# Attention slot softmax: the shift and the row sums move from VectorE to ScalarE, reading the turned scores from PSUM

A Trainium2 kernel in raw Bass, reviewed for correctness before it was run.

## The reference

~~~python
import numpy as np
import jax
import jax.numpy as jnp
def _softmax(x, axis=-1):
    return jax.nn.softmax(x, axis=axis)
def _gelu(x):
    return jax.nn.gelu(x, approximate=True)
def _silu(x):
    return jax.nn.silu(x)
def _sigmoid(x):
    return jax.nn.sigmoid(x)
def _layernorm(x, axis=-1, eps=1e-05):
    m = jnp.mean(x, axis=axis, keepdims=True)
    v = jnp.var(x, axis=axis, keepdims=True)
    return (x - m) / jnp.sqrt(v + eps)
def _scatter_add(tgt, idx, src, axis=0):
    return tgt.at[idx].add(src)
def _segment_sum(src, seg, n):
    return jax.ops.segment_sum(src, seg, n)
kernel_name = 'mk_macaron_d1_jaxref_r4_27bbfe'
def setup_inputs(seed: int=0):
    np.random.seed(seed)
    _w = jnp.asarray
    def _L0_attn_setup():
        import jax, jax.numpy as jnp
        import numpy as np
        B, T, D = (1, 512, 512)
        H, DK, DV, M = (16, 64, 128, 64)
        KEY_DIM, VALUE_DIM = (H * DK, H * DV)
        EPS = 1e-05
        CLAMP_MIN, CLAMP_MAX = (-32.0, 32.0)
        XAVIER_GAIN = 2.0 ** (-2.5)
        def _chunk_abc(q, k, v, s):
            scale = q.shape[-1] ** (-0.5)
            z = jax.lax.cumlogsumexp(s, axis=2)
            g = jnp.exp(jnp.concatenate([z[:, :, :1], z[:, :, :-1]], axis=2) - z)
            p = jnp.exp(s - z)
            tfirst = lambda x: jnp.moveaxis(x, 2, 0)
            qT, kT, vT, pT, gT = map(tfirst, (q * scale, k, v, p, g))
            b, h = (q.shape[0], q.shape[1])
            hk0 = jnp.zeros((b, h, q.shape[-1], s.shape[-1]), q.dtype)
            def step_k(hk, x):
                q_t, k_t, p_t, g_t = x
                hk = hk * g_t[:, :, None, :] + k_t[..., None] * p_t[:, :, None, :]
                return (hk, jnp.einsum('bhk,bhkm->bhm', q_t, hk))
            _, okT = jax.lax.scan(step_k, hk0, (qT, kT, pT, gT))
            pvT = jax.nn.softmax(okT, axis=-1)
            hv0 = jnp.zeros((b, h, s.shape[-1], v.shape[-1]), q.dtype)
            def step_v(hv, x):
                pv_t, v_t, p_t, g_t = x
                hv = hv * g_t[..., None] + p_t[..., None] * v_t[:, :, None, :]
                return (hv, jnp.einsum('bhm,bhmv->bhv', pv_t, hv))
            _, ovT = jax.lax.scan(step_v, hv0, (pvT, vT, pT, gT))
            return jnp.moveaxis(ovT, 0, 2)
        key = jax.random.key(seed)
        ks = jax.random.split(key, 8)
        def w(k, fan_in, fan_out):
            std = XAVIER_GAIN * np.sqrt(2.0 / (fan_in + fan_out))
            return jax.random.normal(k, (fan_in, fan_out), jnp.float32) * std
        return {'hidden_states': jax.random.normal(ks[0], (B, T, D), jnp.float32), 'Wq': w(ks[1], D, KEY_DIM), 'Wk': w(ks[2], D, KEY_DIM), 'Wv': w(ks[3], D, VALUE_DIM), 'Wg': w(ks[4], D, VALUE_DIM), 'Ws': w(ks[5], D, H * M), 'Wo': w(ks[6], VALUE_DIM, D), 'g_norm_weight': jnp.ones((DV,), jnp.float32)}
    _L0_attn_in = _L0_attn_setup()
    def _L0_ffn_setup():
        import jax, jax.numpy as jnp
        import numpy as np
        DIM = 512
        HIDDEN = 2048
        NUM_EXPERTS = 2
        BATCH, SEQ = (4, 256)
        key = jax.random.key(seed)
        k1, k2, k3, k4 = jax.random.split(key, 4)
        x = jax.random.normal(k1, (BATCH, SEQ, DIM), dtype=jnp.float32)
        w_router = jax.random.normal(k2, (NUM_EXPERTS, DIM), dtype=jnp.float32) * (1.0 / np.sqrt(DIM))
        w_fc = jax.random.normal(k3, (NUM_EXPERTS, HIDDEN, DIM), dtype=jnp.float32) * (1.0 / np.sqrt(DIM))
        w_proj = jax.random.normal(k4, (NUM_EXPERTS, DIM, HIDDEN), dtype=jnp.float32) * (1.0 / np.sqrt(HIDDEN))
        return {'x': x, 'w_router': w_router, 'w_fc': w_fc, 'w_proj': w_proj}
    _L0_ffn_in = _L0_ffn_setup()
    _d = {'L0_attn_hidden_states': _L0_attn_in['hidden_states'], 'L0_attn_Wq': _L0_attn_in['Wq'], 'L0_attn_Wk': _L0_attn_in['Wk'], 'L0_attn_Wv': _L0_attn_in['Wv'], 'L0_attn_Wg': _L0_attn_in['Wg'], 'L0_attn_Ws': _L0_attn_in['Ws'], 'L0_attn_Wo': _L0_attn_in['Wo'], 'L0_attn_g_norm_weight': _L0_attn_in['g_norm_weight'], 'L0_ffn_w_router': _L0_ffn_in['w_router'], 'L0_ffn_w_fc': _L0_ffn_in['w_fc'], 'L0_ffn_w_proj': _L0_ffn_in['w_proj']}
    _x0 = _d['L0_attn_hidden_states']
    _d['L0_attn_hidden_states'] = jax.random.normal(jax.random.fold_in(jax.random.key(seed), 1), (2, 1024, 512), dtype=_x0.dtype)
    del _x0
    return _d
def reference(L0_attn_hidden_states, L0_attn_Wq, L0_attn_Wk, L0_attn_Wv, L0_attn_Wg, L0_attn_Ws, L0_attn_Wo, L0_attn_g_norm_weight, L0_ffn_w_router, L0_ffn_w_fc, L0_ffn_w_proj):
    def _L0_attn_ref(hidden_states, Wq, Wk, Wv, Wg, Ws, Wo, g_norm_weight):
        import jax, jax.numpy as jnp
        import numpy as np
        B, T, D = (1, 512, 512)
        H, DK, DV, M = (16, 64, 128, 64)
        KEY_DIM, VALUE_DIM = (H * DK, H * DV)
        EPS = 1e-05
        CLAMP_MIN, CLAMP_MAX = (-32.0, 32.0)
        XAVIER_GAIN = 2.0 ** (-2.5)
        def _chunk_abc(q, k, v, s):
            scale = q.shape[-1] ** (-0.5)
            z = jax.lax.cumlogsumexp(s, axis=2)
            g = jnp.exp(jnp.concatenate([z[:, :, :1], z[:, :, :-1]], axis=2) - z)
            p = jnp.exp(s - z)
            tfirst = lambda x: jnp.moveaxis(x, 2, 0)
            qT, kT, vT, pT, gT = map(tfirst, (q * scale, k, v, p, g))
            b, h = (q.shape[0], q.shape[1])
            hk0 = jnp.zeros((b, h, q.shape[-1], s.shape[-1]), q.dtype)
            def step_k(hk, x):
                q_t, k_t, p_t, g_t = x
                hk = hk * g_t[:, :, None, :] + k_t[..., None] * p_t[:, :, None, :]
                return (hk, jnp.einsum('bhk,bhkm->bhm', q_t, hk))
            _, okT = jax.lax.scan(step_k, hk0, (qT, kT, pT, gT))
            pvT = jax.nn.softmax(okT, axis=-1)
            hv0 = jnp.zeros((b, h, s.shape[-1], v.shape[-1]), q.dtype)
            def step_v(hv, x):
                pv_t, v_t, p_t, g_t = x
                hv = hv * g_t[..., None] + p_t[..., None] * v_t[:, :, None, :]
                return (hv, jnp.einsum('bhm,bhmv->bhv', pv_t, hv))
            _, ovT = jax.lax.scan(step_v, hv0, (pvT, vT, pT, gT))
            return jnp.moveaxis(ovT, 0, 2)
        b, t, _ = hidden_states.shape
        to_heads = lambda x, d: jnp.transpose(x.reshape(b, t, H, d), (0, 2, 1, 3))
        q = to_heads(hidden_states @ Wq, DK)
        k = to_heads(hidden_states @ Wk, DK)
        v = to_heads(hidden_states @ Wv, DV)
        s = jnp.clip(to_heads(hidden_states @ Ws, M), CLAMP_MIN, CLAMP_MAX)
        o = jnp.transpose(_chunk_abc(q, k, v, s), (0, 2, 1, 3))
        g = (hidden_states @ Wg).reshape(b, t, H, DV)
        o = o * jax.lax.rsqrt(jnp.mean(jnp.square(o), axis=-1, keepdims=True) + EPS) * g_norm_weight
        o = o * (g * jax.nn.sigmoid(g))
        return o.reshape(b, t, VALUE_DIM) @ Wo
    def _L0_ffn_ref(x, w_router, w_fc, w_proj):
        import jax, jax.numpy as jnp
        import numpy as np
        DIM = 512
        HIDDEN = 2048
        NUM_EXPERTS = 2
        BATCH, SEQ = (4, 256)
        bsz, seq, dim = x.shape
        num_experts = w_router.shape[0]
        x_flat = x.reshape(-1, dim)
        logits = x_flat @ w_router.T
        probs = jax.nn.softmax(logits, axis=-1)
        top_idx = jnp.argmax(probs, axis=-1)
        top_weight = jnp.take_along_axis(probs, top_idx[:, None], axis=1)[:, 0]
        h = jnp.einsum('nd,ehd->enh', x_flat, w_fc)
        a = jnp.square(jnp.where(h >= 0, h, 0.5 * h))
        expert_out = jnp.einsum('enh,edh->end', a, w_proj)
        mask = (top_idx[None, :] == jnp.arange(num_experts)[:, None]).astype(x.dtype)
        out = jnp.einsum('end,en->nd', expert_out, mask * top_weight[None, :])
        return out.reshape(bsz, seq, dim)
    x = L0_attn_hidden_states
    x = x + 0.5 * _L0_ffn_ref(_layernorm(x, axis=-1), L0_ffn_w_router, L0_ffn_w_fc, L0_ffn_w_proj)
    x = x + _L0_attn_ref(_layernorm(x, axis=-1), L0_attn_Wq, L0_attn_Wk, L0_attn_Wv, L0_attn_Wg, L0_attn_Ws, L0_attn_Wo, L0_attn_g_norm_weight)
    x = x + 0.5 * _L0_ffn_ref(_layernorm(x, axis=-1), L0_ffn_w_router, L0_ffn_w_fc, L0_ffn_w_proj)
    return x
_drawn_inputs = setup_inputs
def setup_inputs(seed=0):
    import zlib
    import numpy as np
    out = dict(_drawn_inputs(seed))
    spreads = {'L0_attn_g_norm_weight': (1.0, 0.6)}
    factors = {'L0_attn_Wq': 64.0,
     'L0_attn_Wk': 64.0,
     'L0_attn_Wv': 2.853,
     'L0_attn_Wg': 2.726,
     'L0_attn_Ws': 33.692}
    for name, (base, spread) in spreads.items():
        noise = np.random.default_rng([zlib.crc32(name.encode()), seed]).standard_normal(out[name].shape)
        drawn = base * np.exp(spread * noise) if base else spread * noise
        out[name] = jnp.asarray(drawn.astype(out[name].dtype))
    for name, factor in factors.items():
        out[name] = (out[name] * factor).astype(out[name].dtype)
    return out
~~~

## The kernel before

This version passed the check below.

Parts that the change does not touch are left out, as marked.

~~~python
from contextlib import ExitStack
import concourse.bass as bass
from concourse import mybir
F32 = mybir.dt.float32
F32R = mybir.dt.float32r
I32 = mybir.dt.int32
ALU = mybir.AluOpType
ACT = mybir.ActivationFunctionType
AX = mybir.AxisListType
P = 128
BATCH, SEQ, D = 2, 1024, 512
TOK = BATCH * SEQ
TILES = TOK // P
KC = D // P
EPS = 1e-5
EXPERTS, HIDDEN = 2, 2048
HT = HIDDEN // P
GROUP = 512
GROUPS = TOK // GROUP
SLOTS = GROUPS + 1
BLOCK = GROUP // 2
BLOCKS = TOK // BLOCK
GT = GROUP // P
RT = 4
RING = 4
GATHERS = 6
AHEAD = 2
assert HT % RING == 0 and HT == TILES and TILES == RT * GT
HEADS, DK, DV, M = 16, 64, 128, 64
PAIRS = HEADS // 2
CHUNK = P
UNIT = 512
UC = UNIT // CHUNK
UNITS = TOK // UNIT
HALVES = SEQ // UNIT
CLAMP = 32.0
QKS = KC * 3 * P
VG = KC * 4 * P
WO = 2 * D
PIECE = 1024
PIECES = [(0, QKS // 2), (QKS // 2, QKS // 2), (QKS, PIECE), (QKS + PIECE, PIECE), (QKS + VG, WO)]
def phase_constants(nc, top):
    c = {}
    c["ident"] = top.enter_context(nc.sbuf_tensor("ident", [P, P], F32))
    c["causal"] = top.enter_context(nc.sbuf_tensor("causal", [P, P], F32))
    c["ones"] = top.enter_context(nc.sbuf_tensor("ones", [P, P], F32))
    c["later"] = top.enter_context(nc.sbuf_tensor("later", [P, P], F32))
    c["minus_half"] = top.enter_context(nc.sbuf_tensor("minus_half", [P, TILES], F32))
    const_set = top.enter_context(nc.semaphore("const_set"))
    const_done = top.enter_context(nc.semaphore("const_done"))
# ... lines 51 to 78 left out
def phase_feed_forward(nc, top, tag, c, x_in, router, wff, watt, xres, norms, r, aw, half_weight, gather_row, slot_table, sorted_rows, slot_rows,
                       loaded=None, sorted_marks=None, y_out=None):
    with ExitStack() as ctx:
        sb = lambda n, s, d=F32: ctx.enter_context(nc.sbuf_tensor(tag + n, s, d))
        sem = lambda n: top.enter_context(nc.semaphore(tag + n))
# ... lines 84 to 124 left out
        ps_y = [ctx.enter_context(nc.psum_tensor(f"{tag}ff_ps_y{t}", [P, D], F32)) for t in range(GT)]
        ps_h = [ctx.enter_context(nc.psum_tensor(f"{tag}ff_ps_h{t}", [P, GROUP], F32)) for t in range(2)]
        ps_x = [ctx.enter_context(nc.psum_tensor(f"{tag}ff_ps_x{t}", [P, GROUP], F32)) for t in range(2)]
# ... lines 128 to 339 left out
        def _(dve):
# ... lines 341 to 383 left out
            place_step(steps[-1])
            dve.scalar_tensor_tensor(out=mag[:], in0=gap[:], scalar=-1.0, in1=gap[:], op0=ALU.mult, op1=ALU.max).then_inc(mag_done, 1)
            step(dve.tensor_scalar(border[:, 0:1], cum[:, TILES - 1:TILES], -1.0, float(TOK), ALU.mult, ALU.add))
            dve.tensor_scalar(blocks[:], slot[:], float(BLOCK), border[:, 0:1], ALU.mult, ALU.is_lt)
# ... lines 388 to 410 left out
            if y_out is not None:
                dve.tensor_copy(marks[:, :, 0], tok[:])
                step(dve.tensor_tensor(marks[:, :, 1], half_weight[:], inside[:], ALU.mult))
                dve.tensor_tensor(half_weight[:], half_weight[:], marks[:, :, 1], ALU.subtract).then_inc(marks_ready, 1)
            def split_w(j, t):
                dve.wait_ge(w_hi_done, j * HT + t + 1 + RING)
                dve.tensor_tensor(w_lo[:, t % RING, :], stage[:, t % RING, :], w_hi[:, t % RING, :].bitcast(F32),
                                  ALU.subtract).then_inc(w_lo_done, 1)
            def split_x(j, width, k0, k1):
                for k in range(k0, k1):
                    dve.wait_ge(x_hi_done, j * KC + k + 1)
                    dve.tensor_tensor(xT_lo[:, k, 0:width], ps_x[k % 2][:, 0:width], xT_hi[:, k, 0:width].bitcast(F32),
                                      ALU.subtract).then_inc(x_lo_done, 1)
            dve.sem_inc(w_lo_done, RING)
            dve.sem_inc(y_dve, 1)
# ... lines 426 to 430 left out
            def add_row(i):
                dve.wait_ge(loaded[i % GATHERS], loaded_before[i % GATHERS] + 16 * (i // GATHERS + 1))
                dve.scalar_tensor_tensor(out=xres[:, i, :], in0=ring[i % GATHERS], scalar=half_weight[:, i:i + 1],
                                         in1=xres[:, i, :], op0=ALU.mult, op1=ALU.add).then_inc(added, 1)
            def slot_body(j, width, after):
                finishes = y_out is not None and not after
# ... lines 437 to 439 left out
                for t in range(HT):
                    if t == 0:
                        split_w(j, AHEAD)
                    dve.wait_ge(square_done, j * HT + t + 3)
                    dve.tensor_scalar(factor[:, t % 2, 0:width], ps_h[t % 2][:, 0:width], 0.0, 0.25, ALU.is_ge, ALU.max).then_inc(factor_done, 1)
                    dve.wait_ge(factor_done, j * HT + t + 3)
                    dve.tensor_tensor(a[:, t % 2, 0:width], square[:, t % 2, 0:width], factor[:, t % 2, 0:width], ALU.mult).then_inc(a_done, 1)
# ... lines 447 to 455 left out
                    dve.tensor_tensor(a_lo[:, t % RING, 0:width], a[:, t % 2, 0:width], a_hi[:, t % RING, 0:width].bitcast(F32),
                                      ALU.subtract).then_inc(a_lo_done, 1)
                    if after and t + AHEAD >= HT:
                        split_w(j, t + AHEAD)
                if after:
                    split_x(j + 1, after, 2, KC)
                if finishes:
                    dve.wait_ge(back_loaded, 16 * (BLOCK // P))
                    dve.wait_ge(down_done, j * HT + HT + RING)
                    for i in range(BLOCK // P):
                        dve.scalar_tensor_tensor(out=y[:, i, :], in0=ps_y[i][:, :], scalar=late[:, i, 1:2], in1=y[:, i, :],
                                                 op0=ALU.mult, op1=ALU.add).then_inc(back_added, 1)
                    return
                dve.wait_ge(y_free, j + 1)
# ... lines 470 to 526 left out
HK_STEPS = [UC if k % HALVES == 0 else UC - 1 for k in range(UNITS)]
HK_AT = [sum(HK_STEPS[:k]) for k in range(UNITS + 1)]
def phase_attention(nc, top, c, watt, gnorm, slot_rows, gather_row, half_weight, xres, norms, routing, loaded, sorted_rows, aw):
    with ExitStack() as ctx:
        sb = lambda n, s, d=F32: ctx.enter_context(nc.sbuf_tensor(n, s, d))
        sem = lambda n: top.enter_context(nc.semaphore(n))
# ... lines 533 to 535 left out
        gn = sb("at_gn", [DV, 1])
        qT = sb("at_qT", [P, 2, UNIT])
        kT = sb("at_kT", [P, UNIT])
        eT = sb("at_eT", [P, 2, UNIT])
        zT = sb("at_zT", [P, UNIT])
        zlast = sb("at_zlast", [P, 1])
        v = sb("at_v", [P, 2, UC, 2 * DV])
        gate = sb("at_gate", [P, 2, UC, 2 * DV])
        en = sb("at_en", [P, UC, P])
        kn = sb("at_kn", [P, UC, P])
        rzT = sb("at_rzT", [P, UNIT])
        am = sb("at_am", [P, 2, UC, P])
        hk = sb("at_hk", [P, UC, P])
        hv = sb("at_hv", [P, UC, DV])
        okT = sb("at_okT", [P, UNIT])
        ok = sb("at_ok", [P, UC, P])
        pv = sb("at_pv", [P, UC, P])
        pT = sb("at_pT", [P, UNIT])
        u = sb("at_u", [P, 2, UC, DV])
        uT_hi = sb("at_uT_hi", [P, 2, 2, 2 * P], F32R)
        uT_lo = sb("at_uT_lo", [P, 2, 2, 2 * P], F32R)
        highest = sb("at_highest", [P, 2 * UC])
        den = sb("at_den", [P, 2 * UC])
        ss = sb("at_ss", [P, 2 * UC])
        ms = sb("at_ms", [P, 2 * UC])
        coef = sb("at_coef", [P, 2 * UC])
        PJ = [ctx.enter_context(nc.psum_tensor(f"at_pj{b}", [P, 512], F32)) for b in range(2)]
        R = [ctx.enter_context(nc.psum_tensor(f"at_r{b}", [P, 512], F32)) for b in range(6)]
        ring = [x[:, n, :, :].rearrange("p a b -> p (a b)") for x in (am, u) for n in range(2)]
        ring += [hv[:, :, :].rearrange("p a b -> p (a b)"), rzT[:, :]]
        xn = [x[:, :, :].rearrange("p a b -> p (a b)") for x in (en, kn, ok, pv)]
        row_added, shift_done, xn_done, x_turned = sem("at_row_added"), sem("at_shift_done"), sem("at_xn_done"), sem("at_x_turned")
        x_hi, x_lo = sem("at_x_hi"), sem("at_x_lo")
        assert len(ring) == GATHERS == len(R) and len(xn) == UC
        rt_rows = sb("at_rt_rows", [P, UC // 2, D])
        rt_xn = [rt_rows[:, n, :] for n in range(UC // 2)] + [stage[:, n * D:(n + 1) * D] for n in range(UC // 2)]
        rt_spare = [x[:, :, :].rearrange("p a b -> p (a b)") for x in (pv, en, ok, kn)]
        rt_later, rt_total = R[4][:, 0:UC], R[4][:, UC:2 * UC]
        rt_step, is1_done, rank_mm, rows_ready, scattered = (
            sem("at_rt_step"), sem("at_is1_done"), sem("at_rank_mm"), sem("at_rows_ready"), sem("at_scattered"))
        gn_loaded = sem("at_gn_loaded")
        piece_loaded, piece_hi, piece_lo = aw["piece_loaded"], aw["piece_hi"], aw["piece_lo"]
        piece_scaled = sem("at_piece_scaled")
        bn = sb("at_bn", [P, UC, 6])
        mv, vare, nmean, rstd, shift = (norms[n] for n in ("mv", "vare", "nmean", "rstd", "shift"))
        bn_done, mv_done, var_ready, rstd_done = sem("at_bn_done"), sem("at_mv_done"), sem("at_var_ready"), sem("at_rstd_done")
        tiles = lambda m: slice(m * UC, (m + 1) * UC)
        q_mm, k_mm, s_mm, vg_mm = sem("at_q_mm"), sem("at_k_mm"), sem("at_s_mm"), sem("at_vg_mm")
        q_out, k_out, s_clipped, e_done, z_done = sem("at_q_out"), sem("at_k_out"), sem("at_s_clipped"), sem("at_e_done"), sem("at_z_done")
        z_kept = sem("at_z_kept")
        v_out, tanh_done, gate_done = sem("at_v_out"), sem("at_tanh_done"), sem("at_gate_done")
        e_tr, k_tr = sem("at_e_tr"), sem("at_k_tr")
        en_out, kn_out, rz_done = sem("at_en_out"), sem("at_kn_out"), sem("at_rz_done")
        dk_mm, hk_done = sem("at_dk_mm"), sem("at_hk_done")
        a_mm, a_masked = sem("at_a_mm"), sem("at_a_masked")
        ok_mm, ok_scaled, highest_done, ok_shifted = sem("at_ok_mm"), sem("at_ok_scaled"), sem("at_highest_done"), sem("at_ok_shifted")
        pv_done, den_done = sem("at_pv_done"), sem("at_den_done")
        ok_tr, p_tr, p_out = sem("at_ok_tr"), sem("at_p_tr"), sem("at_p_out")
        b_mm, b_masked = sem("at_b_mm"), sem("at_b_masked")
        dv_mm, hv_done = sem("at_dv_mm"), sem("at_hv_done")
        o_mm, squared, ss_done, eps_done, ms_done, coef_done, u_done = (
            sem("at_o_mm"), sem("at_squared"), sem("at_ss_done"), sem("at_eps_done"), sem("at_ms_done"), sem("at_coef_done"), sem("at_u_done"))
        u_tr, u_hi, u_lo = sem("at_u_tr"), sem("at_u_hi"), sem("at_u_lo")
        wo_mm, added = sem("at_wo_mm"), sem("at_added")
        block = ctx.enter_context(nc.Block())
        NP = len(PIECES)
        wq = lambda w, k, part: w[:, k * 3 * P + part * P:k * 3 * P + (part + 1) * P]
        wvg = lambda w, k: w[:, QKS + k * 4 * P:QKS + (k + 1) * 4 * P]
        wo = lambda w, h: w[:, QKS + VG + h * D:QKS + VG + (h + 1) * D]
        def count(i, k, per, done):
            return i * (UNITS * per) + (k * per + done + 1)
        @block.sync
        def _(sp):
            sp.dma_start(gn[:, :], gnorm).then_inc(gn_loaded, 16)
            def load(i, n, pair, piece):
                col, width = PIECES[piece]
                sp.wait_ge(piece_lo, i * NP + n + 4 + 1)
                sp.dma_start(stage[:, 0:width], watt[bass.ds(pair, 1), :, col:col + width].rearrange("a p n -> (a p) n")).then_inc(piece_loaded, 16)
# ... lines 614 to 619 left out
        def _(pool):
            pool.sem_inc(coef_done, 1)
            def lo_piece(n, piece):
                col, width = PIECES[piece]
                pool.wait_ge(piece_hi, n + 1)
                pool.tensor_tensor(w_lo[:, col:col + width], stage[:, 0:width], w_hi[:, col:col + width].bitcast(F32),
                                   ALU.subtract).then_inc(piece_lo, 1)
            def gather(m):
                for t in range(m * UC, (m + 1) * UC):
                    if t >= GATHERS:
                        pool.wait_ge(row_added, t - GATHERS + 1)
                    pool.indirect_dma_start(out=ring[t % GATHERS], out_offset=None, in_=slot_rows,
                                            in_offset=bass.IndirectOffsetOnAxis(ap=gather_row[:, t:t + 1], axis=0)).then_inc(loaded[t % GATHERS], 16)
            gather(0)
            for m in range(UNITS):
# ... lines 635 to 641 left out
            def pair(i, last):
                def norm(k):
                    for h in range(2):
                        cols = slice(h * UC, (h + 1) * UC)
                        pool.wait_ge(ms_done, count(i, k, 2, h + 1))
                        pool.tensor_tensor(coef[:, cols], ms[:, cols], c["minus_half"][:, cols], ALU.pow).then_inc(coef_done, 1)
                pool.wait_ge(piece_loaded, i * (NP * 16) + 5 * 16)
                pool.tensor_tensor(stage[:, 0:WO], stage[:, 0:WO], gn[:, 0:1].to_broadcast([P, WO]), ALU.mult).then_inc(piece_scaled, 1)
                lo_piece(i * NP + 4, 4)
                def next_norm(k):
# ... lines 652 to 675 left out
        def _(act):
# ... lines 677 to 682 left out
            def q_scale(i, k):
                act.wait_ge(q_mm, count(i, k, 1, 0))
                act.activation(qT[:, k % 2, :], PJ[(7 * k) % 2][:, :], ACT.Copy, scale=float(DK) ** -0.5).then_inc(q_out, 1)
            def e_exp(i, k):
                act.wait_ge(s_clipped, count(i, k, 1, 1))
                act.activation(eT[:, k % 2, :], eT[:, k % 2, :], ACT.Exp).then_inc(e_done, 1)
            def vg_read(i, k, t):
                bank = PJ[(7 * k + 3 + t) % 2]
                act.wait_ge(vg_mm, count(i, k, UC, t))
                act.activation(v[:, k % 2, t, :], bank[:, 0:2 * DV], ACT.Copy).then_inc(v_out, 1)
                act.activation(gate[:, k % 2, t, :], bank[:, 2 * DV:4 * DV], ACT.Tanh, scale=0.5).then_inc(tanh_done, 1)
            def norm_and_split(m):
                act.wait_ge(shift_done, m + 1)
                if m > 0:
                    act.wait_ge(x_turned, m * KC)
                for n in range(UC):
                    t = m * UC + n
                    act.activation(xn[n], xres[:, t, :], ACT.Identity, bias=shift[:, t:t + 1], scale=rstd[:, t:t + 1]).then_inc(xn_done, 1)
                for kk in range(KC):
                    act.wait_ge(x_turned, m * KC + kk + 1)
                    act.activation(xT_hi[:, kk, m * UNIT:(m + 1) * UNIT], R[(m * KC + kk) % GATHERS][:, :], ACT.Copy).then_inc(x_hi, 1)
            norm_and_split(0)
            q_scale(0, 0)
            norm_and_split(1)
            norm_and_split(2)
            e_exp(0, 0)
            vg_read(0, 0, 0)
            vg_read(0, 0, 1)
            norm_and_split(3)
            vg_read(0, 0, 2)
            vg_read(0, 0, 3)
            def pair(i, last):
                for k in range(UNITS):
                    more = not last or k < UNITS - 1
                    act.wait_ge(e_tr, count(i, k, 1, 0))
                    act.activation(en[:, :, :], R[0][:, :].rearrange("p (a b) -> p a b", a=UC), ACT.Copy).then_inc(en_out, 1)
                    if more:
                        q_scale(i, k + 1)
                    if k == 0:
                        act.wait_ge(wo_mm, count(i, k, UC, 0))
                        hi_piece(i + 1, 4)
                    if k == UNITS - 1 and more:
                        hi_piece(i * (NP * 16) + 9 * 16, 3)
                    act.wait_ge(ok_shifted, count(i, k, 1, 1))
                    act.activation(pv[:, :, :], ok[:, :, :], ACT.Exp).then_inc(pv_done, 1)
                    if more:
                        e_exp(i, k + 1)
                        vg_read(i, k + 1, 0)
                    if more:
                        vg_read(i, k + 1, 1)
                    if last and k > 0:
                        act.wait_ge(shift_done, UNITS + k)
                        if k > 1:
                            act.wait_ge(scattered, 16 * UC * (k - 1))
                        for t in range((k - 1) * UC, k * UC):
                            act.activation(rt_xn[t % UC], xres[:, t, :], ACT.Identity, bias=shift[:, t:t + 1], scale=rstd[:, t:t + 1]).then_inc(xn_done, 1)
                    if k == UNITS - 2 and not last:
                        act.wait_ge(s_mm, count(i, k + 1, 1, 0))
                        hi_piece(i * (NP * 16) + 6 * 16, 0)
                    for b in range(2):
                        act.wait_ge(o_mm, count(i, k, 2, b))
                        act.activation(u[:, b, :, :].rearrange("p a d -> p (a d)"), R[b][:, :], ACT.Square).then_inc(squared, 1)
                    if more:
                        vg_read(i, k + 1, 2)
                    if k == UNITS - 2 and not last:
                        hi_piece(i * (NP * 16) + 7 * 16, 1)
                    for b in range(2):
                        if more and b == 1:
                            vg_read(i, k + 1, 3)
                        act.wait_ge(u_tr, count(i, k, 2, b))
                        act.activation(uT_hi[:, b, :, :].rearrange("p h t -> p (h t)"), R[2 + b][:, :], ACT.Copy).then_inc(u_hi, 1)
                    if k == UNITS - 2 and not last:
                        hi_piece(i * (NP * 16) + 8 * 16, 2)
            with act.Fori(0, PAIRS - 1) as i:
                pair(i, False)
            pair(PAIRS - 1, True)
        @block.vector
        def _(dve):
            for s in (k_out, s_clipped, z_done, gate_done, kn_out, rz_done, hk_done, a_masked, ok_scaled, highest_done, ok_shifted,
                      den_done, p_out, b_masked, hv_done, ss_done, eps_done, ms_done, u_done, u_lo, added):
                dve.sem_inc(s, 1)
            dve.memset(hk[:, :, :], 0.0)
            n_steps = [0]
            def step(ins):
                n_steps[0] += 1
                ins.then_inc(rt_step, 1)
                dve.wait_ge(rt_step, n_steps[0])
            def k_copy(i, k):
                dve.wait_ge(k_mm, count(i, k, 1, 0))
                dve.tensor_copy(kT[:, :], PJ[(7 * k + 1) % 2][:, :]).then_inc(k_out, 1)
            def s_clip(i, k):
                dve.wait_ge(s_mm, count(i, k, 1, 0))
                dve.tensor_scalar(eT[:, k % 2, :], PJ[(7 * k + 2) % 2][:, :], CLAMP, -CLAMP, ALU.min, ALU.max).then_inc(s_clipped, 1)
            def z_scan(i, k):
                dve.wait_ge(e_done, count(i, k, 1, 1))
                first = k % HALVES == 0
                if not first:
                    dve.wait_ge(z_kept, i * (UNITS // HALVES) + k // HALVES + 1)
                dve.tensor_tensor_scan(out=zT[:, :], data0=eT[:, k % 2, :], data1=eT[:, k % 2, :],
                                       initial=0.0 if first else zlast[:, 0:1], op0=ALU.add, op1=ALU.bypass).then_inc(z_done, 1)
                if first:
                    dve.wait_ge(z_done, count(i, k, 1, 1))
                    dve.tensor_copy(zlast[:, :], zT[:, UNIT - 1:UNIT]).then_inc(z_kept, 1)
            def gate_make(i, k, t):
                dve.wait_ge(tanh_done, count(i, k, UC, t + 1))
                dve.scalar_tensor_tensor(out=gate[:, k % 2, t, :], in0=gate[:, k % 2, t, :], scalar=1.0,
                                         in1=PJ[(7 * k + 3 + t) % 2][:, 2 * DV:4 * DV], op0=ALU.add, op1=ALU.mult).then_inc(gate_done, 1)
            def kn_copy(i, k):
                dve.wait_ge(k_tr, count(i, k, 1, 0))
                dve.tensor_copy(kn[:, :, :], R[1][:, :].rearrange("p (a b) -> p a b", a=UC)).then_inc(kn_out, 1)
            def add_rows(m):
                for t in range(m * UC, (m + 1) * UC + 1):
                    if t < (m + 1) * UC:
                        dve.wait_ge(loaded[t % GATHERS], 16 * (t // GATHERS + 1))
                        dve.scalar_tensor_tensor(out=xres[:, t, :], in0=ring[t % GATHERS], scalar=half_weight[:, t:t + 1],
                                                 in1=xres[:, t, :], op0=ALU.mult, op1=ALU.add).then_inc(row_added, 1)
                    if t > m * UC:
                        dve.wait_ge(row_added, t)
# ... lines 801 to 807 left out
                dve.tensor_scalar(nmean[:, tiles(m)], mv[:, tiles(m), 0], -1.0, None, ALU.mult)
                dve.tensor_scalar(vare[:, tiles(m)], mv[:, tiles(m), 1], EPS, None, ALU.add).then_inc(var_ready, 1)
            def split_lo(m):
                for kk in range(KC):
                    dve.wait_ge(x_hi, m * KC + kk + 1)
                    dve.tensor_tensor(xT_lo[:, kk, m * UNIT:(m + 1) * UNIT], R[(m * KC + kk) % GATHERS][:, :],
                                      xT_hi[:, kk, m * UNIT:(m + 1) * UNIT].bitcast(F32), ALU.subtract).then_inc(x_lo, 1)
            add_rows(0)
            add_rows(1)
# ... lines 817 to 830 left out
            def tile_statistics(i, k, cc):
                dve.wait_ge(added, count(i, k, UC, cc + 1))
                last = dve.bn_stats(bn[:, cc, :], xres[:, k * UC + cc, :])
                if cc == UC - 1:
                    last.then_inc(bn_done, 1)
            def unit_statistics(k):
# ... lines 837 to 841 left out
                dve.tensor_scalar(nmean[:, tiles(k)], mv[:, tiles(k), 0], -1.0, None, ALU.mult)
                dve.tensor_scalar(vare[:, tiles(k)], mv[:, tiles(k), 1], EPS, None, ALU.add).then_inc(var_ready, 1)
            def pair(i, last_pair):
                for k in range(UNITS):
                    more = not last_pair or k < UNITS - 1
                    first = k % HALVES == 0
                    dve.wait_ge(z_done, count(i, k, 1, 1))
                    dve.reciprocal(rzT[:, :], zT[:, :]).then_inc(rz_done, 1)
                    dve.wait_ge(dk_mm, count(i, k, 1, 0))
                    for cc in range(UC if first else UC - 1):
                        to = (cc + 1) % UC
                        for h in range(2):
                            rows, cols = slice(64 * h, 64 * h + 64), slice(64 * h, 64 * h + 64)
                            part = R[5][rows, cc * P + 64 * h:cc * P + 64 * h + 64]
                            if first and cc == 0:
                                last = dve.tensor_copy(hk[rows, to, cols], part)
                            else:
                                last = dve.tensor_tensor(hk[rows, to, cols], part, hk[rows, cc, cols], ALU.add)
                        last.then_inc(hk_done, 1)
                        dve.wait_ge(hk_done, i * HK_AT[UNITS] + HK_AT[k] + cc + 2)
                    for b in range(2):
                        dve.wait_ge(a_mm, count(i, k, 2, b))
                        dve.tensor_tensor(am[:, b, :, :],
                                          R[3 + b][:, :].rearrange("p (a t) -> p a t", a=4),
                                          c["causal"][:, :].rearrange("p (a t) -> p a t", a=1).to_broadcast([P, 4, P]), ALU.mult).then_inc(a_masked, 1)
                    if more:
                        k_copy(i, k + 1)
                    dve.wait_ge(ok_mm, count(i, k, 1, 0))
                    dve.wait_ge(rz_done, count(i, k, 1, 1))
                    dve.tensor_tensor(okT[:, :], R[2][:, :], rzT[:, :], ALU.mult).then_inc(ok_scaled, 1)
                    by_head = lambda x: x.rearrange("p a (h m) -> p (a h) m", h=2)
                    turned_ok = R[5][:, :].rearrange("p (a b) -> p a b", a=UC)
                    spread = lambda x: x[:, :].rearrange("p (a b) -> p a b", b=1).to_broadcast([P, 2 * UC, M])
                    dve.wait_ge(ok_tr, count(i, k, 1, 0))
                    dve.tensor_reduce(highest[:, :], by_head(turned_ok), op=ALU.max, axis=AX.X).then_inc(highest_done, 1)
                    dve.wait_ge(highest_done, count(i, k, 1, 1))
                    dve.tensor_tensor(by_head(ok[:, :, :]), by_head(turned_ok), spread(highest), ALU.subtract).then_inc(ok_shifted, 1)
                    if more:
                        s_clip(i, k + 1)
                    dve.wait_ge(pv_done, count(i, k, 1, 1))
                    dve.tensor_reduce(den[:, :], pv[:, :, :].rearrange("p a (h m) -> p h a m", h=2), op=ALU.add, axis=AX.X).then_inc(den_done, 1)
                    dve.wait_ge(p_tr, count(i, k, 1, 0))
                    dve.tensor_tensor(pT[:, :], R[3][:, :], rzT[:, :], ALU.mult).then_inc(p_out, 1)
                    if more:
                        gate_make(i, k + 1, 0)
                    dve.wait_ge(den_done, count(i, k, 1, 1))
                    dve.scalar_tensor_tensor(out=ms[:, :], in0=den[:, :], scalar=4.0 * EPS, in1=den[:, :], op0=ALU.mult, op1=ALU.mult).then_inc(eps_done, 1)
                    if last_pair and k > 0:
                        for cc in range(UC):
                            tile_statistics(i, k - 1, cc)
                        unit_statistics(k - 1)
                    for b in range(2):
                        dve.wait_ge(b_mm, count(i, k, 2, b))
                        dve.tensor_tensor(am[:, b, :, :],
                                          R[4 + b][:, :].rearrange("p (a t) -> p a t", a=4),
                                          c["causal"][:, :].rearrange("p (a t) -> p a t", a=1).to_broadcast([P, 4, P]), ALU.mult).then_inc(b_masked, 1)
                    dve.wait_ge(dv_mm, count(i, k, 1, 0))
                    for cc in range(UC if first else UC - 1):
                        to = (cc + 1) % UC
                        part = R[2][:, cc * DV:(cc + 1) * DV]
                        if first and cc == 0:
                            last = dve.tensor_copy(hv[:, to, :], part)
                        else:
                            last = dve.tensor_tensor(hv[:, to, :], part, hv[:, cc, :], ALU.add)
                        last.then_inc(hv_done, 1)
                        dve.wait_ge(hv_done, i * HK_AT[UNITS] + HK_AT[k] + cc + 2)
                    if more:
                        gate_make(i, k + 1, 1)
                        z_scan(i, k + 1)
                    if last_pair and k > 0:
# ... lines 912 to 916 left out
                        choose(dve, step, routing, tiles(k - 1), is1_done)
                    dve.wait_ge(eps_done, count(i, k, 1, 1))
                    for b in range(2):
                        cols = slice(4 * b, 4 * b + 4)
                        dve.wait_ge(squared, count(i, k, 2, b + 1))
                        dve.tensor_reduce(ss[:, cols], u[:, b, :, :], op=ALU.add, axis=AX.X).then_inc(ss_done, 1)
                        dve.wait_ge(ss_done, count(i, k, 2, b + 1))
                        dve.scalar_tensor_tensor(out=ms[:, cols], in0=ss[:, cols], scalar=4.0 / DV, in1=ms[:, cols], op0=ALU.mult, op1=ALU.add).then_inc(ms_done, 1)
                    dve.wait_ge(coef_done, count(i, k, 2, 2))
                    for b in range(2):
                        for cc, h in ((2 * b, 0), (2 * b, 1), (2 * b + 1, 0), (2 * b + 1, 1)):
                            last = dve.scalar_tensor_tensor(out=u[:, h, cc, :], in0=R[h][:, cc * P:(cc + 1) * P], scalar=coef[:, 4 * h + cc:4 * h + cc + 1],
                                                            in1=gate[:, k % 2, cc, h * DV:(h + 1) * DV], op0=ALU.mult, op1=ALU.mult)
                        last.then_inc(u_done, 1)
                    if last_pair and k > 0:
                        place(dve, step, routing, tiles(k - 1), rt_later, rt_total, rank_mm, 2 * k, rows_ready)
                    for b in range(2):
# ... lines 934 to 936 left out
                        dve.tensor_tensor(uT_lo[:, b, :, :].rearrange("p h t -> p (h t)"), R[2 + b][:, :],
                                          uT_hi[:, b, :, :].rearrange("p h t -> p (h t)").bitcast(F32), ALU.subtract).then_inc(u_lo, 1)
                    if more:
                        gate_make(i, k + 1, 3)
                        kn_copy(i, k + 1)
                    for cc in range(UC):
                        dve.wait_ge(wo_mm, count(i, k, UC, cc + 1))
                        dve.tensor_tensor(xres[:, k * UC + cc, :], R[4 + cc % 2][:, :], xres[:, k * UC + cc, :], ALU.add).then_inc(added, 1)
                        if not more:
                            tile_statistics(i, k, cc)
# ... lines 947 to 952 left out
        def _(pe):
# ... lines 954 to 963 left out
            def project_q(i, k):
                pe.wait_ge(gate_done, count(i, k, UC, -1))
                turned(i, k, 0, q_mm)
            def project_k(i, k):
                pe.wait_ge(gate_done, count(i, k, UC, 0))
                turned(i, k, 1, k_mm)
            def project_s(i, k):
                pe.wait_ge(q_out, count(i, k, 1, 1))
                turned(i, k, 2, s_mm)
            def project_vg(i, k, t):
                if t == 0:
                    pe.wait_ge(k_out, count(i, k, 1, 1))
                elif t == 1:
                    pe.wait_ge(s_clipped, count(i, k, 1, 1))
                else:
                    pe.wait_ge(gate_done, count(i, k, UC, t - 1))
                tok = slice((k % UNITS) * UNIT + t * P, (k % UNITS) * UNIT + (t + 1) * P)
                for kk in range(KC):
# ... lines 982 to 1010 left out
            def turn_ek(i, k):
# ... lines 1012 to 1014 left out
                last.then_inc(e_tr, 1)
                pe.wait_ge(k_out, count(i, k, 1, 1))
                for cc in range(UC):
                    last = pe.transpose(R[1][:, chunk(cc)], kT[:, chunk(cc)], c["ident"][:])
                last.then_inc(k_tr, 1)
            turn_ek(0, 0)
            def pair(i, last_pair):
                for k in range(UNITS):
# ... lines 1023 to 1029 left out
                    pe.wait_ge(en_out, count(i, k, 1, 1))
                    pe.wait_ge(kn_out, count(i, k, 1, 1))
                    pe.wait_ge(added, count(i, k, UC, 0))
                    for cc in range(UC if first else UC - 1):
                        for h in range(2):
# ... lines 1035 to 1043 left out
                    if more:
                        project_k(i, k + 1)
                    pe.wait_ge(u_lo, count(i, k, 2, 0))
                    pe.wait_ge(a_masked, count(i, k, 2, 2))
                    for cc in range(UC):
                        for h in range(2):
                            last = pe.matmul(R[2][half(h), chunk(cc)], en[:, cc, half(h)], am[:, h, cc, :],
                                             start=(cc == 0), stop=(first and cc == 0), skip_group_check=True)
                    pe.wait_ge(hk_done, i * HK_AT[UNITS] + HK_AT[k + 1] + 1)
                    for cc in range(1 if first else 0, UC):
                        last = pe.matmul(R[2][:, chunk(cc)], hk[:, cc, :], qT[:, b2, chunk(cc)], start=False, stop=True, skip_group_check=True)
                    last.then_inc(ok_mm, 1)
                    if more:
                        project_s(i, k + 1)
                    pe.wait_ge(ok_scaled, count(i, k, 1, 1))
                    for cc in range(UC):
                        last = pe.transpose(R[5][:, chunk(cc)], okT[:, chunk(cc)], c["ident"][:])
# ... lines 1061 to 1063 left out
                    if more:
                        project_vg(i, k + 1, 0)
                    pe.wait_ge(pv_done, count(i, k, 1, 1))
                    for cc in range(UC):
                        last = pe.transpose(R[3][:, chunk(cc)], pv[:, cc, :], c["ident"][:])
                    last.then_inc(p_tr, 1)
                    if more:
                        project_vg(i, k + 1, 1)
                    pe.wait_ge(p_out, count(i, k, 1, 1))
                    for cc in range(UC):
                        for h in range(2):
# ... lines 1075 to 1083 left out
                    for h in range(2):
                        pe.wait_ge(b_masked, count(i, k, 2, h + 1))
                        for cc in range(UC):
                            last = pe.matmul(R[h][:, chunk(cc)], am[:, h, cc, :], v[:, b2, cc, h * DV:(h + 1) * DV],
# ... lines 1088 to 1125 left out
def macaron(nc, x, wff, router, watt, gnorm, out):
    sorted_rows = nc.dram_tensor("sorted_rows", [TOK, D], F32, kind="Internal").ap()
    sorted_marks = nc.dram_tensor("sorted_marks", [TOK, 2], F32, kind="Internal").ap()
    slot_rows = nc.dram_tensor("slot_rows", [TOK + BLOCK, D], F32, kind="Internal").ap()
    with ExitStack() as top:
        sb = lambda n, s, d=F32: top.enter_context(nc.sbuf_tensor(n, s, d))
# ... lines 1132 to 1142 left out
        for n in ("piece_loaded", "piece_hi", "piece_lo"):
            aw[n] = top.enter_context(nc.semaphore("at_" + n))
        loaded = [top.enter_context(nc.semaphore(f"loaded{n}")) for n in range(GATHERS)]
# ... lines 1146 to 1154 left out
def kernel(**inputs):
# ... lines 1156 to 1176 left out
    args = [nc.dram_tensor(n, a.shape, mybir.dt.from_np(a.dtype), kind="ExternalInput").ap() for n, a in arrays.items()]
    out = nc.dram_tensor("out", [TOK, D], F32, kind="ExternalOutput").ap()
# ... lines 1179 to 1182 left out
~~~

## The change

The softmax over the 64 slots of each head is meant to cost VectorE two fewer passes per unit. The scores are scaled by -1 as they leave PSUM, so that a minimum over the turned scores is already the negated maximum and can serve as the bias of an Exp with `scale=-1.0`. ScalarE then reads the turned scores straight from `R[5]`, one activation per chunk and head, and writes the row sums into `den` through `accum_out`. The buffer `highest` and the semaphores `highest_done`, `ok_shifted` and `den_done` are no longer needed.

~~~diff
--- before.py
+++ after.py
@@ -553,9 +553,9 @@
         pT = sb("at_pT", [P, UNIT])
         u = sb("at_u", [P, 2, UC, DV])
         uT_hi = sb("at_uT_hi", [P, 2, 2, 2 * P], F32R)
         uT_lo = sb("at_uT_lo", [P, 2, 2, 2 * P], F32R)
-        highest = sb("at_highest", [P, 2 * UC])
+        lowest = sb("at_lowest", [P, 2 * UC])
         den = sb("at_den", [P, 2 * UC])
         ss = sb("at_ss", [P, 2 * UC])
         ms = sb("at_ms", [P, 2 * UC])
         coef = sb("at_coef", [P, 2 * UC])
@@ -587,10 +587,10 @@
         e_tr, k_tr = sem("at_e_tr"), sem("at_k_tr")
         en_out, kn_out, rz_done = sem("at_en_out"), sem("at_kn_out"), sem("at_rz_done")
         dk_mm, hk_done = sem("at_dk_mm"), sem("at_hk_done")
         a_mm, a_masked = sem("at_a_mm"), sem("at_a_masked")
-        ok_mm, ok_scaled, highest_done, ok_shifted = sem("at_ok_mm"), sem("at_ok_scaled"), sem("at_highest_done"), sem("at_ok_shifted")
-        pv_done, den_done = sem("at_pv_done"), sem("at_den_done")
+        ok_mm, ok_scaled, lowest_done = sem("at_ok_mm"), sem("at_ok_scaled"), sem("at_lowest_done")
+        pv_done = sem("at_pv_done")
         ok_tr, p_tr, p_out = sem("at_ok_tr"), sem("at_p_tr"), sem("at_p_out")
         b_mm, b_masked = sem("at_b_mm"), sem("at_b_masked")
         dv_mm, hv_done = sem("at_dv_mm"), sem("at_hv_done")
         o_mm, squared, ss_done, eps_done, ms_done, coef_done, u_done = (
@@ -722,10 +722,16 @@
                         act.wait_ge(wo_mm, count(i, k, UC, 0))
                         hi_piece(i + 1, 4)
                     if k == UNITS - 1 and more:
                         hi_piece(i * (NP * 16) + 9 * 16, 3)
-                    act.wait_ge(ok_shifted, count(i, k, 1, 1))
-                    act.activation(pv[:, :, :], ok[:, :, :], ACT.Exp).then_inc(pv_done, 1)
+                    act.wait_ge(lowest_done, count(i, k, 1, 1))
+                    act.wait_ge(eps_done, count(i, k, 1, 0))
+                    for cc in range(UC):
+                        for h in range(2):
+                            n = 2 * cc + h
+                            exp = act.activation(pv[:, cc, h * M:(h + 1) * M], R[5][:, cc * P + h * M:cc * P + (h + 1) * M], ACT.Exp,
+                                                  bias=lowest[:, n:n + 1], scale=-1.0, accum_out=den[:, h * UC + cc:h * UC + cc + 1])
+                    exp.then_inc(pv_done, 1)
                     if more:
                         e_exp(i, k + 1)
                         vg_read(i, k + 1, 0)
                     if more:
@@ -757,10 +763,10 @@
                 pair(i, False)
             pair(PAIRS - 1, True)
         @block.vector
         def _(dve):
-            for s in (k_out, s_clipped, z_done, gate_done, kn_out, rz_done, hk_done, a_masked, ok_scaled, highest_done, ok_shifted,
-                      den_done, p_out, b_masked, hv_done, ss_done, eps_done, ms_done, u_done, u_lo, added):
+            for s in (k_out, s_clipped, z_done, gate_done, kn_out, rz_done, hk_done, a_masked, ok_scaled, lowest_done,
+                      p_out, b_masked, hv_done, ss_done, eps_done, ms_done, u_done, u_lo, added):
                 dve.sem_inc(s, 1)
             dve.memset(hk[:, :, :], 0.0)
             n_steps = [0]
             def step(ins):
@@ -867,25 +873,20 @@
                     if more:
                         k_copy(i, k + 1)
                     dve.wait_ge(ok_mm, count(i, k, 1, 0))
                     dve.wait_ge(rz_done, count(i, k, 1, 1))
-                    dve.tensor_tensor(okT[:, :], R[2][:, :], rzT[:, :], ALU.mult).then_inc(ok_scaled, 1)
+                    dve.scalar_tensor_tensor(out=okT[:, :], in0=R[2][:, :], scalar=-1.0, in1=rzT[:, :], op0=ALU.mult, op1=ALU.mult).then_inc(ok_scaled, 1)
                     by_head = lambda x: x.rearrange("p a (h m) -> p (a h) m", h=2)
                     turned_ok = R[5][:, :].rearrange("p (a b) -> p a b", a=UC)
-                    spread = lambda x: x[:, :].rearrange("p (a b) -> p a b", b=1).to_broadcast([P, 2 * UC, M])
                     dve.wait_ge(ok_tr, count(i, k, 1, 0))
-                    dve.tensor_reduce(highest[:, :], by_head(turned_ok), op=ALU.max, axis=AX.X).then_inc(highest_done, 1)
-                    dve.wait_ge(highest_done, count(i, k, 1, 1))
-                    dve.tensor_tensor(by_head(ok[:, :, :]), by_head(turned_ok), spread(highest), ALU.subtract).then_inc(ok_shifted, 1)
+                    dve.tensor_reduce(lowest[:, :], by_head(turned_ok), op=ALU.min, axis=AX.X).then_inc(lowest_done, 1)
                     if more:
                         s_clip(i, k + 1)
-                    dve.wait_ge(pv_done, count(i, k, 1, 1))
-                    dve.tensor_reduce(den[:, :], pv[:, :, :].rearrange("p a (h m) -> p h a m", h=2), op=ALU.add, axis=AX.X).then_inc(den_done, 1)
                     dve.wait_ge(p_tr, count(i, k, 1, 0))
                     dve.tensor_tensor(pT[:, :], R[3][:, :], rzT[:, :], ALU.mult).then_inc(p_out, 1)
                     if more:
                         gate_make(i, k + 1, 0)
-                    dve.wait_ge(den_done, count(i, k, 1, 1))
+                    dve.wait_ge(pv_done, count(i, k, 1, 1))
                     dve.scalar_tensor_tensor(out=ms[:, :], in0=den[:, :], scalar=4.0 * EPS, in1=den[:, :], op0=ALU.mult, op1=ALU.mult).then_inc(eps_done, 1)
                     if last_pair and k > 0:
                         for cc in range(UC):
                             tile_statistics(i, k - 1, cc)
~~~

## The check

The check is the build for the chip, then a run in the instruction-level simulator with its race detector on. The run must end, and the outputs must be finite and agree with the reference within bounds. The ways it can end:

A. it passes
B. a data race: two accesses to the same memory (SBUF, PSUM or DRAM) that nothing orders, a PSUM bank conflict among them
C. a semaphore race: a wait that different increments can meet, or an increment or clear that is not ordered with a wait and can change what the wait sees
D. deadlock or hang: instructions wait on each other for ever, whether the build finds the cycle, the simulator stops, or the run times out
E. NaN or inf turns up in an output or on the way
F. wrong values: finite, but they differ from the reference by more than the check allows
G. a read of memory that was never written or still holds another tile's data, or an access out of bounds
H. the build refuses the kernel: no space, an operand or instruction that the hardware rules do not allow, or a check of the builder such as low-precision accumulation
I. the chip stops the program with an error

## The review, before the run

Each letter is a chance that the check ends that way. Let g = i*UNITS + k, so `count(i, k, 1, d)` = g + d + 1.

**R[5], which ScalarE now reads.** This bank deserves the least trust.
- PE fills it with four transposes of 128 columns, so all 512 columns are written. VectorE waits `ok_tr` and reduces. ScalarE waits `lowest_done`, so both the transposes and VectorE's read are ordered before the first Exp.
- While the eight Exps run, VectorE does `s_clip` on a PJ bank and then waits for `p_tr`. PE does `project_vg(i, k + 1, 0)` on a PJ bank and then stops at `pe.wait_ge(pv_done, count(i, k, 1, 1))`.
- The next writer of `R[5]` is the second masked product (read as `R[4 + b]`), issued after that wait.
- `pv_done` sits on the eighth Exp only. ScalarE is in order, and the kernel already relies on `last.then_inc` for `hk_done` and `u_done`.
- Lines 1061 to 1063 are not shown. They lie between the transposes and that wait, so a write to `R[5]` there would now collide.

**den.**
- ScalarE writes it and VectorE reads it in the `ms` instruction, which now waits `pv_done` at g+2. That is the same value as the old wait, so the initial increment is unchanged.
- For reuse, `act.wait_ge(eps_done, count(i, k, 1, 0))` asks for g+1. VectorE adds 1 at the start and 1 per unit, so g+1 means unit g-1 has read `den`. At g=0 the initial increment meets it.
- The order of columns is h*UC+cc, the same as the old "p h a m" reduction and as `coef[:, 4 * h + cc]`.

**lowest.**
- VectorE writes column 2*cc+h through `by_head` "(a h)", and ScalarE reads `n = 2 * cc + h`.
- `lowest_done` gets its initial 1 in the VectorE list, so unit g brings it to g+2, the value awaited.
- The write of unit g+1 comes after VectorE's `pv_done` wait of unit g, which follows the last Exp's bias read.

**pv.**
- The next unit's Exps wait `lowest_done`, which follows VectorE's wait on this unit's `p_tr`. PE's transposes have therefore read `pv` by then.
- VectorE no longer reads `pv`. `ok` loses its softmax role but remains valid storage for `xn` and `rt_spare`.

**Deadlock.** VectorE signals `lowest_done` before it waits for `p_tr`. PE needs only `pv_done` for that transpose, and ScalarE needs `lowest_done` plus an older `eps_done`. The later `pv_done` wait on VectorE is already implied by `p_tr`. There is no cycle, in the loop or in the peeled last pair.

**Semaphore races.** `lowest_done` and `eps_done` have VectorE as their sole incrementer in the shown code. Unit g's `eps_done` increment cannot precede ScalarE's wait of that unit, because it needs `pv_done` first. All shown uses of the removed names are gone.

**Numerics.**
- `okT` = -ok and `lowest` = -max(ok), so Exp(-1*(-ok) + lowest) = exp(ok - max), which is at most 1. The ScalarE page says the affine is one fused multiply-add with a single rounding, so the argument matches the former subtraction.
- `okT` feeds only the transposes in the shown code, so the sign flip does not leak. `den` is at least about 1.
- `accum_out` must deliver a fresh sum for each activation. That is the ordinary meaning of an accumulator output, and `den` is F32, so only the order of summation differs.

**Operands.** A per-partition bias with an immediate scale, a 64-column PSUM read, `ALU.min` in a free-axis reduction, and one PSUM input plus one SBUF input to `scalar_tensor_tensor` are all legal. Space is unchanged and the number of semaphores shrinks.

Chances: A 89%, B 3%, C 1%, D 1%, E 1%, F 2%, G 1%, H 2%, I 0%.

Forecast: A

## The result

The version passed the check. It also gave the right result on a Trainium2 chip.

## An earlier try

An earlier version of this change deadlocked:

~~~text
DeadlockException: Deadlock detected!
simulate(): machine quiescent with 47 timeline(s) still parked — deadlock:
  core 0 I-10444: parked on SemWait { wait: SyncWait { sync_type: semaphore, id: 104, ant_name: Some("at_piece_lo"), wait_mode: sem_ge_reg, wait_value: None, wait_reg: Some("SP_tmp_3387") }, receive_overhead_ns: 0 }
  core 0 I-3523: parked on SemWait { wait: SyncWait { sync_type: semaphore, id: 204, ant_name: Some("at_ms_done"), wait_mode: sem_ge_reg, wait_value: None, wait_reg: Some("Pool_tmp_3520") }, receive_overhead_ns: 35 }
  core 0 I-3525: parked on DeviceAcquire { device: Engine { engine: Pool, component: WAIT_STAGE }, role: OTHER, parts: DeviceParts { mask: 65535, mode: 0 } }
  core 0 I-3820: parked on SemWait { wait: SyncWait { sync_type: semaphore, id: 151, ant_name: Some("at_shift_done"), wait_mode: sem_ge_imm, wait_value: Some(5), wait_reg: None }, receive_overhead_ns: 8 }
  core 0 I-3821: parked on DeviceAcquire { device: Engine { engine: Activation, component: WAIT_STAGE }, role: OTHER, parts: DeviceParts { mask: 65535, mode: 0 } }
[cut]
~~~

From that version to this one:

~~~diff
--- before.py
+++ after.py
@@ -722,21 +722,21 @@
                         act.wait_ge(wo_mm, count(i, k, UC, 0))
                         hi_piece(i + 1, 4)
                     if k == UNITS - 1 and more:
                         hi_piece(i * (NP * 16) + 9 * 16, 3)
                     act.wait_ge(lowest_done, count(i, k, 1, 1))
                     act.wait_ge(eps_done, count(i, k, 1, 0))
                     for cc in range(UC):
                         for h in range(2):
                             n = 2 * cc + h
-                            last = act.activation(pv[:, cc, h * M:(h + 1) * M], R[5][:, cc * P + h * M:cc * P + (h + 1) * M], ACT.Exp,
+                            exp = act.activation(pv[:, cc, h * M:(h + 1) * M], R[5][:, cc * P + h * M:cc * P + (h + 1) * M], ACT.Exp,
                                                   bias=lowest[:, n:n + 1], scale=-1.0, accum_out=den[:, h * UC + cc:h * UC + cc + 1])
-                    last.then_inc(pv_done, 1)
+                    exp.then_inc(pv_done, 1)
                     if more:
                         e_exp(i, k + 1)
                         vg_read(i, k + 1, 0)
                     if more:
                         vg_read(i, k + 1, 1)
                     if last and k > 0:
                         act.wait_ge(shift_done, UNITS + k)
                         if k > 1:
                             act.wait_ge(scattered, 16 * UC * (k - 1))
~~~

## Why

**What the earlier try decides.** It differs only in one Python name: the Exp instruction was bound to `last` instead of `exp`. In ScalarE's program `last` is the parameter of `def pair(i, last)`. After the Exps of unit 0 it held an instruction, which counted as true, even in `pair(i, False)` inside the loop.
- UNITS is 2048/512 = 4. At k = 1 the guard `if last and k > 0:` then built `act.wait_ge(shift_done, UNITS + k)`, a wait for 5. The log shows ScalarE's timeline parked on `at_shift_done` with `wait_value: Some(5)`.
- That waiter stands in a looped pair, before ScalarE's Squares of unit 1. `norm_and_split(3)`, before the loop, needs only 4. The line that increments `shift_done` is not printed, but the statistics for a fifth value come from `unit_statistics(k - 1)` under `if last_pair and k > 0:`, in VectorE's pair after the loop.
- So ScalarE waited for work behind the loop, while VectorE needed ScalarE's `squared` to finish the unit. Pool parked on `at_ms_done`, which follows `squared`, fits this.
- The same slip would also have made `more` false at k = 3 and dropped every `hi_piece` under `not last`. VectorE's and PE's `pair` take `last_pair`, so their reuse of `last` is harmless.

With `exp`, the flag survives and the data hand-offs hold.

**R[5].** PE transposes, VectorE reduces after `ok_tr`, and ScalarE reads after `act.wait_ge(lowest_done, count(i, k, 1, 1))`. PE then stops at `pe.wait_ge(pv_done, count(i, k, 1, 1))` before the masked product that refills the bank. Without the `lowest_done` wait, ScalarE could meet the transposes or VectorE's read in one bank (not run).

**pv and den.** `exp.then_inc(pv_done, 1)` adds 1 after the eighth Exp, so each unit still adds 1 and the old counts hold. On the first Exp, it would let PE transpose a part-written `pv` (not run). One increment per Exp would let the wait for g+2 pass early (not run). VectorE reads `den` after `pv_done`.

**Reuse of den.** `act.wait_ge(eps_done, count(i, k, 1, 0))` asks that the previous unit's read be done. It is a second guard: VectorE waits `eps_done` before its `ss` reduction, hence before the next unit's `lowest_done`. Neither guard was left out in a run.

**Reuse of lowest.** The next reduction follows VectorE's `pv_done` wait, and so every bias read.

**Numbers.** `scalar=-1.0` makes `okT` hold -ok, the minimum is -max, and `scale=-1.0` gives exp(ok - max), at most 1. Losing one of the two signs would break the softmax (not run). Column `2 * cc + h` matches `by_head`, and `h * UC + cc` matches the order of `coef`.

**Not settled.** No run shows that the change is faster, nor what each wait does alone. Lines 1061 to 1063 are vouched for by the pass, not by reading.

## On a chip

The version also gave the right result on a Trainium2 chip, which covers Exp from PSUM with `accum_out` for that run. A right result does not show every ordering is safe under other timing; the Trainium skill's PSUM page says that two engines in one bank and quadrant at the same time raise an error and that colliding reads mostly return wrong data, so the `ok_tr`, `lowest_done` and `pv_done` waits carry the safety of `R[5]` here, by the code.

## The review in hindsight

The forecast was right. The deciding steps were the path of `R[5]` from `ok_tr` through `lowest_done` to PE's `pv_done` wait, the unchanged count of `pv_done`, and the sign and column check.

One real gap: "There is no cycle, in the loop or in the peeled last pair" rests on semaphores alone. It takes for granted that ScalarE's flag `last` still holds its boolean after the new lines. The review checked that removed names were gone, but not that the new name `exp` was free in `pair(i, last)`. That held, yet it is exactly where the earlier try failed. Reading the parameter list beside `if last and k > 0:` would have closed it.

The review also rested the reuse of `den` on ScalarE's `eps_done` wait and did not mention that VectorE's own `eps_done` wait already implies it. This does not touch the verdict.

## What to carry to other kernels

When instructions are added inside a builder function, check every new Python name against its parameters and flags. A rebound flag can change which instructions are emitted, and the result can be a semaphore deadlock at a wait that the edit did not touch. A parked wait with an immediate value is a good lead: work out which guard and which loop index emit that number, and whether its increment belongs to a later part of the program.
